# A change to a kernel

A Trainium2 kernel in raw Bass. Each change is traced through the code before it is run; then its result is given, and at the end why.

## The inputs

From the reference program:

~~~python
kernel_name = 'mk_audio_tower_d1_tok_audfeat512_r4_019199'
~~~

The reference program's inputs, by name, type and shape:

~~~text
x: float32 [128, 125, 128]
L0_tok_Wf: float32 [128, 128]
L0_tok_bf: float32 [128]
L0_tok_Wi: float32 [128, 128]
L0_tok_bi: float32 [128]
L0_tok_Wh: float32 [128, 128]
L0_tok_bh: float32 [128]
L0_attn_mask: bool [512, 512]
L0_attn_padding_mask: bool [4, 512]
L0_attn_wq: float32 [128, 128]
L0_attn_bq: float32 [128]
L0_attn_wk: float32 [128, 128]
L0_attn_bk: float32 [128]
L0_attn_wv: float32 [128, 128]
L0_attn_bv: float32 [128]
L0_attn_wg: float32 [128, 128]
L0_attn_bg: float32 [128]
L0_attn_wo: float32 [128, 128]
L0_attn_bo: float32 [128]
L0_attn_fc1_w: float32 [512, 128]
L0_attn_fc1_b: float32 [512]
L0_attn_fc2_w: float32 [128, 512]
L0_attn_fc2_b: float32 [128]
L0_attn_ln_ffn_g: float32 [512]
L0_attn_ln_ffn_b: float32 [512]
L0_attn_n0_g: float32 [128]
L0_attn_n0_b: float32 [128]
L0_attn_n1_g: float32 [128]
L0_attn_n1_b: float32 [128]
L0_ffn_router_w: float32 [64, 128]
L0_ffn_bias: float32 [64]
L0_ffn_shared_w_gate: float32 [2, 64, 128]
L0_ffn_shared_w_up: float32 [2, 64, 128]
L0_ffn_shared_w_down: float32 [2, 128, 64]
L0_ffn_w_gate: float32 [64, 64, 128]
L0_ffn_w_up: float32 [64, 64, 128]
L0_ffn_w_down: float32 [64, 128, 64]
~~~

## The kernel

This version passes the check below. Parts that the changes do not touch are left out, as marked.

~~~python
import concourse.bass as bass
from concourse import mybir
from contextlib import ExitStack
SEQS, T_IN, D = 128, 125, 128
T = T_IN + 1
GS = 4
GROUPS = SEQS // GS
N = GS * T
HEADS, KD = 8, 16
FC = 4
E, F = 64, 64
PAIRS = E // 2 + 1
# ... lines 13 to 36 stand in the diff
    fp32, f32r = mybir.dt.float32, mybir.dt.float32r
    bf16, fp16 = mybir.dt.bfloat16, mybir.dt.float16
# ... lines 39 to 41 left out
    with ctx:
# ... lines 43 to 46 left out
        def sem(name):
            return ctx.enter_context(nc.semaphore(name))
        whi = sb("whi", [128, 3, PAIRS * 128], f32r)
        wlo = sb("wlo", [128, 3, PAIRS * 128], f32r)
# ... lines 51 to 61 left out
        dmt = sb("dmt", [T, HEADS, T])
        dsum = sb("dsum", [T, HEADS])
        bdm = sb("bdm", [D, D])
        hm = sb("hm", [D, HEADS])
        keepm = sb("keepm", [D, N])
        before = sb("before", [T, T], bf16)
        all1 = sb("all1", [T, T], bf16)
        ones = sb("ones", [T, 1])
        mhalf = sb("mhalf", [T, GS * HEADS])
# ... lines 71 to 77 left out
        col = {n: cols[:, i:i + 1] for i, n in enumerate(
            ["bf", "bi", "bh", "bq", "bg", "bo", "n0_g", "n0_b", "n1_g", "n1_b", "fc2_b"])}
# ... lines 80 to 84 left out
        h0 = sb("h0", [D, N])
        bds = sb("bds", [D, GS * HEADS])
        a_small = sb("a_small", [T, 6, GS * HEADS])
# ... lines 88 to 90 left out
        b_sq = sb("b_sq", [D, 2, N])
        b_x1 = sb("b_x1", [D, N])
        b_mix = sb("b_mix", [D, N])
        hb = sb("hb", [D, N])
# ... lines 95 to 100 left out
        xh = sb("xh", [D, 2, N], f32r)
        xl = sb("xl", [D, 2, N], f32r)
        h1 = sb("h1", [D, 2, N])
# ... lines 104 to 111 left out
        FA = [bank("FA0"), bank("FA1")]
        FB = bank("FB")
        consts_in = sem("consts_in")
        stage_in = [sem(f"stage_in{i}") for i in range(FC)]
        setup_act, setup_dve, setup_pool, setup_pe = sem("setup_act"), sem("setup_dve"), sem("setup_pool"), sem("setup_pe")
        x_in, out_done = sem("x_in"), sem("out_done")
        a_pe, a_act, a_dve, a_pool = sem("a_pe"), sem("a_act"), sem("a_dve"), sem("a_pool")
        b_pe, b_act, b_dve, b_pool = sem("b_pe"), sem("b_act"), sem("b_dve"), sem("b_pool")
        gate_done, up_done, spread_done, down_done = sem("gate_done"), sem("up_done"), sem("spread_done"), sem("down_done")
        silu_done, prod_done, h_done = sem("silu_done"), sem("prod_done"), sem("h_done")
        hh_done, hl_done, out_ready = sem("hh_done"), sem("hl_done"), sem("out_ready")
        block = ctx.enter_context(nc.Block())
        def seqs(t, lo=0):
            return t.rearrange("p (s t) -> p s t", t=T)[:, :, lo:T]
        tile = [ar[:, i, 0:N] for i in range(8)]
        zv = [FA[0][:, 0:GS * T_IN], FA[1][:, 0:GS * T_IN]]
        zs = [v.rearrange("p (s t) -> p s t", t=T_IN) for v in zv]
        body = lambda t: seqs(t, 1)
# ... lines 130 to 132 left out
        osq = ar[0:T, 1, :]
        heads = lambda t: t.rearrange("p (g k) -> p g k", k=KD)
        over_heads = lambda t: t.unsqueeze(2).to_broadcast([T, GS * HEADS, KD])
# ... lines 136 to 141 left out
        router_out = FB[0:T, 0:GS * E].rearrange("p (s e) -> p s e", e=E)
        chunks = [(k, c, min(512, PAIRS * 128 - c)) for k in range(3) for c in range(0, PAIRS * 128, 512)]
        const_loads = [
# ... lines 145 to 152 left out
            (cols[:, 6:7], w["n0_g"]), (cols[:, 7:8], w["n0_b"]), (cols[:, 8:9], w["n1_g"]), (cols[:, 9:10], w["n1_b"]),
            (cols[:, 10:11], w["fc2_b"]), (wfc1[:, :], w["fc1"]), (wfc2[:, :, :], w["fc2"]), (bfc1[:, :], w["fc1_b"]),
            (lng[:, :], w["lng"]), (lnb[:, :], w["lnb"]), (jmat[:, :], w["jmat"]), (wrt[:, :], w["router"]),
            (brt[:, :], w["rbias"].to_broadcast([T, E])), (before[:, :], w["before"]), (all1[:, :], w["all1"]),
            (pick[:, :], w["pick"]),
# ... lines 158 to 173 stand in the diff
            return g * SHARED
        @block.sync
        def _(sp):
# ... lines 177 to 179 left out
            for n, (k, c, width) in enumerate(chunks):
                if n >= FC:
                    sp.wait_ge(setup_act, n - FC + 1)
                    sp.wait_ge(setup_pool, n - FC + 1)
                sp.dma_start(ff[:, n % FC, 0:width], w["experts"][:, k, c:c + width]).then_inc(stage_in[n % FC], 16)
# ... lines 185 to 204 stand in the diff
            mm = nc.tensor.matmul
            def one_pass(outp, lhs, rhs, start=True, stop=True):
# ... lines 207 to 209 left out
            def variance(dst, sq, n, start=True, stop=True):
                for s in range(GS):
                    last = mm(dst[0:T, s:s + 1], sq[:, s * T:(s + 1) * T], nth[:, n:n + 1], start=start and s == 0,
                              stop=stop and s == GS - 1, skip_group_check=True)
                return last
            def spread(dst, rs):
                for s in range(GS):
                    last = mm(dst[:, s * T:(s + 1) * T], rs[:, s:s + 1].to_broadcast([T, 128]), ident[:, :],
                              start=True, stop=True, is_transpose=True)
                return last
            def stage_a(p, a):
                if p == 0:
                    pe.wait_ge(x_in, 16 * (a + 1))
                    if from_group(a, 1):
# ... lines 224 to 260 stand in the diff
                           start=s == 0, stop=False, skip_group_check=True)
                    for h in range(HEADS):
                        mm(FA[0][0:T, :].rearrange("p (s c) -> p s c", c=D)[:, :, h * KD:(h + 1) * KD], dmt[:, h, :],
                           kv[:, :, D + h * KD:D + (h + 1) * KD], start=False, stop=h == HEADS - 1, skip_group_check=True)
                    for s in range(GS):
# ... lines 266 to 277 stand in the diff
                if p == 0:
                    pe.wait_ge(a_dve, did(A_DVE, "r", b))
                    if from_group(b, 1):
# ... lines 281 to 293 stand in the diff
                        mm(FB[:, 0:N], wfc1[:, j * D:(j + 1) * D], b_x1[:, :], start=True, stop=True).then_inc(b_pe, 1)
                if p == 11:
                    pe.wait_ge(b_dve, did(B_DVE, "hs2", b))
                    mm(FB[:, 0:N], jmat[:, :], b_mix[:, :], start=True, stop=True).then_inc(b_pe, 1)
                if p == 13:
                    pe.wait_ge(b_act, did(B_ACT, "fsq1", b))
                    pe.wait_ge(b_dve, did(B_DVE, "c_3", b))
                    variance(FB, b_sq[:, 0, :], 1, start=True, stop=False)
                    variance(FB, b_sq[:, 1, :], 1, start=False, stop=False).then_inc(b_pe, 1)
                if p == 14:
# ... lines 304 to 341 stand in the diff
                        for earlier in range(s):
                            last = mm(FB[0:T, s * E:(s + 1) * E], all1[:, :], mask[:, earlier, :], start=first, stop=False,
                                      skip_group_check=True)
                            first = False
                        if s < GS:
                            last = mm(FB[0:T, s * E:(s + 1) * E], before[:, :], mask[:, s, :], start=first, stop=False,
# ... lines 348 to 354 stand in the diff
                    last.then_inc(b_pe, 1)
            def product(dst, kind, p, hi, lo, start, stop):
                cs = slice(p * 128, (p + 1) * 128)
# ... lines 358 to 360 left out
            def down(p, g, n, buf):
                pe.wait_ge(hl_done, n + 1)
# ... lines 363 to 373 stand in the diff
                            pe.wait_ge(b_pool, did(B_POOL, "xl", g))
                        if from_group(g, 1) or p >= 2:
                            pe.wait_ge(silu_done, n - 1)
                        product(PG[b2], 0, p, xh[:, par, :], xl[:, par, :], True, True).then_inc(gate_done, 1)
                        if p >= 1:
                            pe.wait_ge(prod_done, routed_before(g) + p)
                        elif from_group(g, 1):
                            pe.wait_ge(h_done, n)
                        product(PU, 1, p, xh[:, par, :], xl[:, par, :], True, True).then_inc(up_done, 1)
                        if p != SHARED:
                            if p == 0:
                                pe.wait_ge(b_dve, did(B_DVE, "gt_lo", g))
                            if from_group(g, 1) or p >= 1:
                                pe.wait_ge(h_done, n)
                            mm(PB[:, 0:N], pick[:, p * 128:(p + 1) * 128], gt[:, :], start=True, stop=True)\
                                .then_inc(spread_done, 1)
                        if p >= LAG:
# ... lines 391 to 400 stand in the diff
                last = mm(FB[:, 0:1], wfc2[:, j, :], lnb[:, j:j + 1], start=j == 0, stop=j == FC - 1)
# ... lines 402 to 405 left out
            pipeline(pe, one)
            for p in range(PAIRS - LAG, PAIRS):
                n = (GROUPS - 1) * PAIRS + p
                down(p, GROUPS - 1, n, n % 2)
# ... lines 410 to 485 stand in the diff
                act.wait_ge(h_done, n + 1)
# ... lines 487 to 497 stand in the diff
                        if p == 1 and from_group(g, 1):
                            act.wait_ge(h_done, n - 1)
# ... lines 500 to 511 stand in the diff
            act.wait_ge(consts_in, CONSTS)
            act.wait_ge(setup_dve, 7)
            pipeline(act, one)
            n = GROUPS * PAIRS - 1
            split_h(n, n % 2, True)
        @block.gpsimd
        def _(pool):
# ... lines 519 to 544 stand in the diff
                        if from_group(g, 1) or p >= 2:
# ... lines 546 to 555 stand in the diff
                                   whi[:, k, c:c + width].bitcast(fp32), ALU.subtract).then_inc(setup_pool, 1)
            pool.wait_ge(setup_dve, 7)
            pipeline(pool, one)
        @block.vector
        def _(dve):
            tt, ts, stt = dve.tensor_tensor, dve.tensor_scalar, dve.scalar_tensor_tensor
            add, sub, mul = ALU.add, ALU.subtract, ALU.mult
            def stage_a(p, a):
# ... lines 564 to 662 stand in the diff
                    after("den1")
                    stt(a_small[:, 3, :], a_small[:, 3, :], -1.0, a_small[:, 3, :], mul, ALU.max).then_inc(a_dve, 1)
                    after("den2")
# ... lines 666 to 682 stand in the diff
                    stt(r_t[:, :], FA[1][:, 0:N], col["bo"], tile[2], add, add).then_inc(a_dve, 1)
            def stage_b(p, b, par):
                def after(step):
                    dve.wait_ge(b_dve, did(B_DVE, step, b))
                def var_eps(i, pe_step, eps):
                    dve.wait_ge(b_pe, did(B_PE, pe_step, b))
# ... lines 689 to 700 stand in the diff
                    tt(b_mix[:, :], b_mix[:, :], ff_tile[2], add).then_inc(b_dve, 1)
                    after("hs1")
                    tt(b_mix[:, :], b_mix[:, :], ff_tile[3], add).then_inc(b_dve, 1)
                if p in (11, 12):
                    dve.wait_ge(b_pe, did(B_PE, "mean", b))
                    for j in (2 * (p - 11), 2 * (p - 11) + 1):
# ... lines 707 to 732 stand in the diff
                    dve.memset(carrier[:, 0:1], 0.0)
                    for s in range(GS):
                        last = dve.max(top[:, s, :], lg[:, s, 0:E])
# ... lines 736 to 742 stand in the diff
                        last = dve.match_replace(matched[:, s, :], top[:, s, :], lg[:, s, :], -BIG)
                    last.then_inc(b_dve, 1)
# ... lines 745 to 757 stand in the diff
                    after("keep")
                    tt(nrun[:, :], nrun[:, :], FB[0:T, GS * E:(GS + 1) * E], sub).then_inc(b_dve, 1)
# ... lines 760 to 764 left out
                    after("gk")
# ... lines 766 to 772 stand in the diff
                    dve.tensor_copy(gt[:, :], FB[:, 0:N]).then_inc(b_dve, 1)
                    after("gt_hi")
                    tt(gt[E:2 * E, :], FB[E:2 * E, 0:N], gt[E:2 * E, :], sub).then_inc(b_dve, 1)
# ... lines 776 to 786 stand in the diff
                        dve.wait_ge(up_done, n + 1)
                        if p != SHARED:
                            if from_group(g, 1) or p >= 1:
                                dve.wait_ge(h_done, n)
                            tt(t_t[:, :], s_t[:, b2, :], PU[:, 0:N], mul).then_inc(prod_done, 1)
                            dve.wait_ge(prod_done, routed_before(g) + p + 1)
                            dve.wait_ge(spread_done, routed_before(g) + p + 1)
                            if from_group(g, 1) or p >= 2:
                                dve.wait_ge(hl_done, n - 1)
                            tt(h_t[:, b2, :], t_t[:, :], PB[:, 0:N], mul).then_inc(h_done, 1)
                        else:
                            dve.wait_ge(hl_done, n - 1)
# ... lines 799 to 808 stand in the diff
            dve.memset(h0[:, :], 0.5).then_inc(setup_dve, 4)
# ... lines 810 to 819 left out
            tt(cb[:, :], FB[:, 0:1], col["fc2_b"], add).then_inc(setup_dve, 1)
            dve.wait_ge(setup_dve, SETUP_DVE + 1)
            pipeline(dve, one)
            finish(GROUPS - 1, (GROUPS - 1) % 2)
def kernel(**inputs):
# ... lines 825 to 833 left out
    experts = np.empty((128, 3, PAIRS * 128), f32)
    for kind, (routed, shared) in enumerate((("w_gate", "shared_w_gate"), ("w_up", "shared_w_up"))):
# ... lines 836 to 842 left out
    decay = np.log(f32(1) - f32(2) ** (f32(-5) - np.arange(HEADS, dtype=f32))).astype(f32)
    dm = np.where(diff[None] >= 0, np.exp(diff[None] * decay[:, None, None]), 0).astype(f32)
# ... lines 845 to 850 left out
    arrays = {
# ... lines 852 to 860 left out
        "n1_g": column(i["L0_attn_n1_g"]), "n1_b": column(i["L0_attn_n1_b"]),
# ... lines 862 to 869 left out
        "hm": np.where(head[:, None] == np.arange(HEADS)[None, :], scale, 0).astype(f32),
# ... lines 871 to 881 left out
~~~

## The check

Each version is built for the chip and then run in the instruction-level simulator with its race detector on. The run must end, and the outputs must be finite and agree with the reference within bounds. A version can fail by a data race, a semaphore race, a deadlock, NaN or inf, wrong values, a read of memory that it has not written, or a refusal by the build. The simulator fills memory that was never written with NaN and refuses most reads of bytes that still belong to an earlier tile.

## Change 1, to the kernel above

~~~diff
--- before.py
+++ after.py
@@ -13,24 +13,27 @@
 SHARED = PAIRS - 1
 TOP_K = 6
 CAPACITY = SEQS * T * TOP_K * 2 // E
+SHIFT = 0
 LAG = 2
 BIG = 3.0e38
 A_PE = ["zf_zi", "zh", "center", "var", "spread", "kv", "qg", "outer", "mix", "turn", "wo"]
-A_ACT = ["zf", "zi", "zh", "abs", "exps", "c", "sq", "q", "g", "osq"]
+A_ACT = ["zf", "zi", "zh", "abs", "exps", "sq", "c", "q", "g", "osq"]
 A_DVE = ["mf", "mi", "mh", "n2", "d", "e", "m", "nd", "rd", "mr", "dm", "em",
          "ti", "tf", "pp", "pn", "a", "b", "den", "pd", "r1", "r2", "mv1", "mv2", "val", "s", "h1", "h2", "h3", "h",
          "ve", "src", "kv", "bd", "bds", "mu", "oc", "den1", "den2", "den3", "den4", "ovar", "ove", "on", "og", "r"]
-A_POOL = ["rs", "ors"]
+A_POOL = ["rs", "ors0", "ors1", "ors2", "ors3"]
 B_PE = ["center0", "var0", "spread0", "fc1_0", "fc1_1", "fc1_2", "fc1_3", "mean", "var1a", "var1b", "spread1", "fc2",
         "center2", "var2", "spread2", "center3", "var3", "spread3", "router", "rank", "turn"]
-B_ACT = ["c0", "sq0", "hb", "hp0", "hp1", "hp2", "hp3", "gelu", "fsq0", "fsq1", "fsq2", "fsq3", "rsb",
-         "c2", "sq2", "c3", "sq3", "xh", "exp"]
+B_ACT = ["sq0", "c0", "hb", "hp0", "hp1", "hp2", "hp3", "gelu", "fsq0", "fsq1", "fsq2", "fsq3", "rsb",
+         "sq2", "c2", "sq3", "c3", "xh", "exp"]
 B_DVE = ["ve0", "t0", "x1", "hs0", "hs1", "hs2", "c_0", "c_1", "c_2", "c_3", "ve1", "r2a", "r2",
          "ve2", "y", "h1", "ve3", "xf", "lg", "top", "big", "match", "mask", "shift",
          "z", "em", "sum", "keep", "nrun", "tot", "inv", "gk", "gate", "gt_hi", "gt_lo"]
 B_POOL = ["rs0", "rs1", "rs2", "rs3", "xl"]
 def did(steps, step, g):
     return g * len(steps) + steps.index(step) + 1
+def real(g):
+    return 0 <= g < GROUPS if isinstance(g, int) else True
 def from_group(g, n):
     return g >= n if isinstance(g, int) else True
 def audio_tower_kernel(nc, x, w, out):
@@ -158,16 +161,16 @@
         ]
         CONSTS = 16 * len(const_loads)
         SETUP_DVE = 8
-        def pipeline(eng, body):
-            body(-2, False, False, True)
-            body(-1, False, True, True)
-            body(0, True, True, True)
-            with eng.Fori(1, GROUPS - 3, 2) as g:
-                body(g, True, True, True, 1)
-                body(g + 1, True, True, True, 0)
-            body(GROUPS - 3, True, True, True)
-            body(GROUPS - 2, True, True, False)
-            body(GROUPS - 1, True, False, False)
+        def pipeline(eng, one):
+            for g in range(-3, 1):
+                one(g, g % 2)
+            with eng.Fori(0, GROUPS // 2 - 2) as pair_of_groups:
+                one(pair_of_groups * 2 + 1, 1)
+                one(pair_of_groups * 2 + 2, 0)
+            for g in range(GROUPS - 3, GROUPS):
+                one(g, g % 2)
+        def a_part(p, g):
+            return (p - SHIFT, g + 3) if p >= SHIFT else (p - SHIFT + PAIRS, g + 2)
         def pairs_before(g):
             return g * PAIRS
         def routed_before(g):
@@ -185,20 +188,16 @@
             def load_x(a):
                 sp.wait_ge(a_pe, did(A_PE, "zh", a - 1))
                 sp.dma_start(xin[:, :], x[:, bass.ds(a * GS, GS), :].rearrange("p s t -> p (s t)")).then_inc(x_in, 16)
-            def store(g):
+            def store(g, par):
                 sp.wait_ge(out_ready, g + 1)
-                par = sp_par[0]
                 sp.dma_start(out[:, bass.ds(g * N, N)], h1[:, par, :]).then_inc(out_done, 16)
-            sp_par = [0]
-            def one(g, moe, stage_b, stage_a, par=None):
-                if stage_a and from_group(g, -1):
-                    load_x(g + 2)
-                if moe and from_group(g, 1):
-                    sp_par[0] = (1 - par) if par is not None else (g - 1) % 2
-                    store(g - 1)
+            def one(g, par):
+                if real(g - 1):
+                    store(g - 1, 1 - par)
+                if real(g + 3) and from_group(g + 3, 1):
+                    load_x(g + 3)
             pipeline(sp, one)
-            sp_par[0] = (GROUPS - 1) % 2
-            store(GROUPS - 1)
+            store(GROUPS - 1, (GROUPS - 1) % 2)
             sp.wait_ge(out_done, 16 * GROUPS)
         @block.tensor
         def _(pe):
@@ -224,37 +223,37 @@
                         pe.wait_ge(a_dve, did(A_DVE, "r", a - 1))
                     mm(zv[0], wtok[:, 0, :], xin[:, :], start=True, stop=True)
                     mm(zv[1], wtok[:, 1, :], xin[:, :], start=True, stop=True).then_inc(a_pe, 1)
-                if p == 2:
+                if p == 1:
                     pe.wait_ge(a_act, did(A_ACT, "zf", a))
                     mm(zv[0], wtok[:, 2, :], xin[:, :], start=True, stop=True).then_inc(a_pe, 1)
-                if p == 17:
+                if p == 16:
                     pe.wait_ge(a_dve, did(A_DVE, "h", a))
                     pe.wait_ge(a_act, did(A_ACT, "zh", a))
                     center(FA[0], h0[:, :]).then_inc(a_pe, 1)
-                if p == 18:
+                if p == 17:
                     pe.wait_ge(a_act, did(A_ACT, "sq", a))
                     variance(FA[1], tile[1], 0).then_inc(a_pe, 1)
-                if p == 20:
+                if p == 18:
                     pe.wait_ge(a_pool, did(A_POOL, "rs", a))
                     spread(FA[0], a_small[:, 1, 0:GS]).then_inc(a_pe, 1)
-                if p == 21:
+                if p == 19:
                     pe.wait_ge(a_dve, did(A_DVE, "src", a))
                     for s in range(GS):
                         last = mm(FA[s // 2][0:T, (s % 2) * 2 * D:(s % 2 + 1) * 2 * D], tile[2][:, s * T:(s + 1) * T],
                                   wkv[:, :], start=True, stop=True)
                     last.then_inc(a_pe, 1)
-                if p == 22:
+                if p == 20:
                     pe.wait_ge(a_dve, did(A_DVE, "kv", a))
                     mm(FA[0][:, 0:N], wqgo[:, 0, :], tile[2], start=True, stop=True)
                     mm(FA[1][:, 0:N], wqgo[:, 1, :], tile[2], start=True, stop=True).then_inc(a_pe, 1)
-                if p == 23:
+                if p == 21:
                     pe.wait_ge(a_act, did(A_ACT, "g", a))
                     for s in range(GS):
                         mm(FA[0][:, s * D:(s + 1) * D], kv[:, s, 0:D], kv[:, s, D:2 * D], start=True, stop=True)
                     for s in range(GS):
                         last = mm(FA[1][:, s:s + 1], kv[:, s, 0:D], ones[:, :], start=True, stop=True)
                     last.then_inc(a_pe, 1)
-                if p == 24:
+                if p == 22:
                     pe.wait_ge(a_dve, did(A_DVE, "bds", a))
                     for s in range(GS):
                         mm(FA[0][0:T, s * D:(s + 1) * D], tile[6][:, s * T:(s + 1) * T], bdv[:, s, :],
@@ -266,12 +265,12 @@
                         last = mm(FA[1][0:T, s * HEADS:(s + 1) * HEADS], tile[6][:, s * T:(s + 1) * T],
                                   bds[:, s * HEADS:(s + 1) * HEADS], start=True, stop=True)
                     last.then_inc(a_pe, 1)
-                if p == 30:
+                if p == 28:
                     pe.wait_ge(a_dve, did(A_DVE, "on", a))
                     for s in range(GS):
                         last = nc.tensor.transpose(FA[0][:, s * T:(s + 1) * T], oc[:, s * D:(s + 1) * D], ident[:, :])
                     last.then_inc(a_pe, 1)
-                if p == 31:
+                if p == 29:
                     pe.wait_ge(a_dve, did(A_DVE, "og", a))
                     mm(FA[1][:, 0:N], wqgo[:, 2, :], tile[1], start=True, stop=True).then_inc(a_pe, 1)
             def stage_b(p, b, par):
@@ -281,13 +280,13 @@
                         pe.wait_ge(b_dve, did(B_DVE, "gt_lo", b - 1))
                     center(FB, r_t[:, :]).then_inc(b_pe, 1)
                 if p == 1:
-                    pe.wait_ge(b_act, did(B_ACT, "sq0", b))
+                    pe.wait_ge(b_act, did(B_ACT, "c0", b))
                     variance(FB, b_sq[:, 0, :], 0).then_inc(b_pe, 1)
-                if p == 3:
+                if p == 2:
                     pe.wait_ge(b_pool, did(B_POOL, "rs0", b))
                     spread(FB, b_small[:, 1, 0:GS]).then_inc(b_pe, 1)
                 for j in range(FC):
-                    if p == 4 + j:
+                    if p == 3 + j:
                         pe.wait_ge(b_dve, did(B_DVE, "x1", b))
                         if j:
                             pe.wait_ge(b_act, did(B_ACT, f"hp{j - 1}", b))
@@ -304,38 +303,38 @@
                     pe.wait_ge(b_act, did(B_ACT, "fsq3", b))
                     variance(FB, b_sq[:, 0, :], 1, start=False, stop=False)
                     variance(FB, b_sq[:, 1, :], 1, start=False, stop=True).then_inc(b_pe, 1)
-                if p == 16:
+                if p == 15:
                     pe.wait_ge(b_pool, did(B_POOL, "rs1", b))
                     spread(FB, b_small[:, 3, 0:GS]).then_inc(b_pe, 1)
-                if p == 17:
+                if p == 16:
                     pe.wait_ge(b_act, did(B_ACT, "rsb", b))
                     for j in range(FC):
                         last = mm(FB[:, 0:N], wfc2[:, j, :], ff_tile[j], start=j == 0, stop=j == FC - 1)
                     last.then_inc(b_pe, 1)
-                if p == 18:
+                if p == 17:
                     pe.wait_ge(b_dve, did(B_DVE, "r2", b))
                     center(FB, b_mix[:, :]).then_inc(b_pe, 1)
+                if p == 18:
+                    pe.wait_ge(b_act, did(B_ACT, "c2", b))
+                    variance(FB, b_sq[:, 0, :], 0).then_inc(b_pe, 1)
                 if p == 19:
-                    pe.wait_ge(b_act, did(B_ACT, "sq2", b))
-                    variance(FB, b_sq[:, 0, :], 0).then_inc(b_pe, 1)
-                if p == 21:
                     pe.wait_ge(b_pool, did(B_POOL, "rs2", b))
                     spread(FB, b_small[:, 5, 0:GS]).then_inc(b_pe, 1)
-                if p == 22:
+                if p == 20:
                     pe.wait_ge(b_dve, did(B_DVE, "h1", b))
                     center(FB, h1[:, par, :]).then_inc(b_pe, 1)
-                if p == 23:
-                    pe.wait_ge(b_act, did(B_ACT, "sq3", b))
+                if p == 21:
+                    pe.wait_ge(b_act, did(B_ACT, "c3", b))
                     variance(FB, b_sq[:, 0, :], 0).then_inc(b_pe, 1)
-                if p == 25:
+                if p == 22:
                     pe.wait_ge(b_pool, did(B_POOL, "rs3", b))
                     spread(FB, b_small[:, 7, 0:GS]).then_inc(b_pe, 1)
-                if p == 27:
+                if p == 23:
                     pe.wait_ge(b_dve, did(B_DVE, "xf", b))
                     for s in range(GS):
                         last = mm(FB[0:T, s * E:(s + 1) * E], b_c[:, s * T:(s + 1) * T], wrt[:, :], start=True, stop=True)
                     last.then_inc(b_pe, 1)
-                if p == 28:
+                if p == 25:
                     pe.wait_ge(b_dve, did(B_DVE, "mask", b))
                     first = True
                     for s in range(GS + 1):
@@ -348,7 +347,7 @@
                                       skip_group_check=True)
                             first = False
                     last.then_inc(b_pe, 1)
-                if p == 31:
+                if p == 29:
                     pe.wait_ge(b_dve, did(B_DVE, "gate", b))
                     for s in range(GS):
                         last = nc.tensor.transpose(FB[:, s * T:(s + 1) * T], g2[:, s, :], ident[:, :])
@@ -363,11 +362,9 @@
                 if p == 0 and from_group(g, 1):
                     pe.wait_ge(out_ready, g)
                 product(ACC, 2, p, hh[:, buf, :], hl[:, buf, :], p == 0, p == SHARED).then_inc(down_done, 1)
-            def one(g, moe, with_b, with_a, par=None):
-                if par is None:
-                    par = g % 2
+            def one(g, par):
                 for p in range(PAIRS):
-                    if moe:
+                    if real(g):
                         n = pairs_before(g) + p
                         b2 = (par + p) % 2
                         if p == 0:
@@ -391,10 +388,11 @@
                             down(p - LAG, g, n - LAG, b2)
                         elif from_group(g, 1):
                             down(PAIRS + p - LAG, g - 1, n - LAG, b2)
-                    if with_b:
+                    if real(g + 1):
                         stage_b(p, g + 1, 1 - par)
-                    if with_a:
-                        stage_a(p, g + 2)
+                    q, a = a_part(p, g)
+                    if real(a):
+                        stage_a(q, a)
             pe.wait_ge(consts_in, CONSTS)
             pe.wait_ge(setup_dve, SETUP_DVE - 1)
             for j in range(FC):
@@ -410,76 +408,78 @@
         @block.scalar
         def _(act):
             go = nc.scalar.activation
-            def stage_a(p, a):
-                if p == 1:
+            def stage_a(p, early, a):
+                if p == 1 and early:
                     act.wait_ge(a_pe, did(A_PE, "zf_zi", a))
                     go(body(tile[0]), zs[0], ACT.Identity, bias=col["bf"]).then_inc(a_act, 1)
                     go(body(tile[1]), zs[1], ACT.Identity, bias=col["bi"]).then_inc(a_act, 1)
-                if p == 3:
+                if p == 2 and not early:
                     act.wait_ge(a_pe, did(A_PE, "zh", a))
                     go(body(tile[2]), zs[0], ACT.Identity, bias=col["bh"]).then_inc(a_act, 1)
+                if p == 3 and not early:
                     act.wait_ge(a_dve, did(A_DVE, "mi", a))
                     go(body(tile[0]), body(tile[0]), ACT.Abs)
                     go(body(tile[1]), body(tile[1]), ACT.Abs).then_inc(a_act, 1)
-                if p == 7:
+                if p == 6 and not early:
                     act.wait_ge(a_act, did(A_ACT, "abs", a))
                     act.wait_ge(a_dve, did(A_DVE, "em", a))
                     for t, sign in ((tile[0], -1.0), (tile[1], -1.0), (tile[5], 1.0), (tile[4], 1.0), (step_t[:, :], 1.0),
                                     (tile[7], 1.0), (tile[3], -1.0), (tile[2], 1.0)):
                         last = go(body(t), body(t), ACT.Exp, scale=sign)
                     last.then_inc(a_act, 1)
-                if p == 18:
+                if p == 17 and early:
                     act.wait_ge(a_pe, did(A_PE, "center", a))
+                    go(tile[1], FA[0][:, 0:N], ACT.Square).then_inc(a_act, 1)
                     go(tile[0], FA[0][:, 0:N], ACT.Copy).then_inc(a_act, 1)
-                    go(tile[1], FA[0][:, 0:N], ACT.Square).then_inc(a_act, 1)
-                if p == 23:
+                if p == 21 and early:
                     act.wait_ge(a_pe, did(A_PE, "qg", a))
                     go(tile[6], FA[0][:, 0:N], ACT.Identity, bias=col["bq"]).then_inc(a_act, 1)
                     go(tile[7], FA[1][:, 0:N], ACT.Silu, bias=col["bg"]).then_inc(a_act, 1)
-                if p == 26:
+                if p == 23 and not early:
                     act.wait_ge(a_dve, did(A_DVE, "oc", a))
                     go(osq, oc, ACT.Square).then_inc(a_act, 1)
             def center_square(pe_step, b):
                 act.wait_ge(b_pe, did(B_PE, pe_step, b))
+                go(b_sq[:, 0, :], FB[:, 0:N], ACT.Square).then_inc(b_act, 1)
                 go(b_c[:, :], FB[:, 0:N], ACT.Copy).then_inc(b_act, 1)
-                go(b_sq[:, 0, :], FB[:, 0:N], ACT.Square).then_inc(b_act, 1)
-            def stage_b(p, b, par):
-                if p == 1:
+            def stage_b(p, early, b, par):
+                if p == 1 and early:
                     center_square("center0", b)
+                if p == 2 and not early:
                     if from_group(b, 1):
                         act.wait_ge(b_dve, did(B_DVE, "h1", b - 1))
                     go(hb[:, :], h0[:, :], ACT.Identity, bias=col["n1_b"]).then_inc(b_act, 1)
                 for j in range(FC):
-                    if p == 5 + j:
+                    if p == 4 + j and early:
                         act.wait_ge(b_pe, did(B_PE, f"fc1_{j}", b))
                         go(ff_tile[j], FB[:, 0:N], ACT.Identity, bias=bfc1[:, j:j + 1]).then_inc(b_act, 1)
-                if p == 9:
+                if p == 8 and not early:
                     act.wait_ge(b_act, did(B_ACT, "hp3", b))
                     for j in range(FC):
                         last = go(ff_tile[j], ff_tile[j], ACT.Gelu)
                     last.then_inc(b_act, 1)
-                if p == 12:
+                if p == 12 and not early:
                     for j in (0, 1):
                         act.wait_ge(b_dve, did(B_DVE, f"c_{j}", b))
                         go(b_sq[:, j, :], ff_tile[j], ACT.Square).then_inc(b_act, 1)
-                if p == 13:
+                if p == 14 and early:
                     act.wait_ge(b_pe, did(B_PE, "var1a", b))
                     for j in (2, 3):
                         act.wait_ge(b_dve, did(B_DVE, f"c_{j}", b))
                         go(b_sq[:, j - 2, :], ff_tile[j], ACT.Square).then_inc(b_act, 1)
-                if p == 17:
+                if p == 16 and early:
                     act.wait_ge(b_pe, did(B_PE, "spread1", b))
                     go(b_mix[:, :], FB[:, 0:N], ACT.Copy).then_inc(b_act, 1)
-                if p == 19:
+                if p == 18 and early:
                     center_square("center2", b)
-                if p == 23:
+                if p == 21 and early:
                     center_square("center3", b)
-                if p == 26:
+                if p == 23 and not early:
                     act.wait_ge(b_dve, did(B_DVE, "xf", b))
                     if from_group(b, 2):
                         act.wait_ge(up_done, pairs_before(b - 1))
                     go(xh[:, par, :], b_c[:, :], ACT.Copy).then_inc(b_act, 1)
-                if p == 29:
+                if p == 25 and not early:
                     act.wait_ge(b_dve, did(B_DVE, "shift", b))
                     go(ee, ee, ACT.Exp).then_inc(b_act, 1)
             def split_h(n, buf, has_down):
@@ -487,11 +487,9 @@
                 if has_down:
                     act.wait_ge(down_done, n - 1)
                 go(hh[:, buf, :], h_t[:, buf, :], ACT.Copy).then_inc(hh_done, 1)
-            def one(g, moe, with_b, with_a, par=None):
-                if par is None:
-                    par = g % 2
+            def one(g, par):
                 for p in range(PAIRS):
-                    if moe:
+                    if real(g):
                         n = pairs_before(g) + p
                         b2 = (par + p) % 2
                         act.wait_ge(gate_done, n + 1)
@@ -500,12 +498,17 @@
                         elif p != 1 and (from_group(g, 1) or p >= 2):
                             act.wait_ge(prod_done, routed_before(g) + p - 1)
                         go(s_t[:, b2, :], PG[b2][:, 0:N], ACT.Silu).then_inc(silu_done, 1)
-                        if from_group(g, 1) or p >= 1:
-                            split_h(n - 1, 1 - b2, from_group(g, 1) or p >= 3)
-                    if with_b:
-                        stage_b(p, g + 1, 1 - par)
-                    if with_a:
-                        stage_a(p, g + 2)
+                    q, a = a_part(p, g)
+                    if real(g + 1):
+                        stage_b(p, True, g + 1, 1 - par)
+                    if real(a):
+                        stage_a(q, True, a)
+                    if real(g) and (from_group(g, 1) or p >= 1):
+                        split_h(n - 1, 1 - b2, from_group(g, 1) or p >= 3)
+                    if real(g + 1):
+                        stage_b(p, False, g + 1, 1 - par)
+                    if real(a):
+                        stage_a(q, False, a)
             for n, (k, c, width) in enumerate(chunks):
                 act.wait_ge(stage_in[n % FC], 16 * (n // FC + 1))
                 go(whi[:, k, c:c + width], ff[:, n % FC, 0:width], ACT.Copy).then_inc(setup_act, 1)
@@ -519,26 +522,26 @@
             def power(sem_done, dst, src, width):
                 pool.tensor_tensor(dst, src, mhalf[:, 0:width], ALU.pow).then_inc(sem_done, 1)
             def stage_a(p, a):
-                if p == 19:
+                if p == 16:
                     pool.wait_ge(a_dve, did(A_DVE, "ve", a))
                     power(a_pool, a_small[:, 1, 0:GS], a_small[:, 0, 0:GS], GS)
-                if p == 27:
-                    pool.wait_ge(a_dve, did(A_DVE, "ove", a))
-                    power(a_pool, a_small[:, 5, :], a_small[:, 4, :], GS * HEADS)
+                for i in range(GS):
+                    if p == 23 + i:
+                        pool.wait_ge(a_dve, did(A_DVE, "ove", a))
+                        hs = slice(i * HEADS, (i + 1) * HEADS)
+                        power(a_pool, a_small[:, 5, hs], a_small[:, 4, hs], HEADS)
             def stage_b(p, b, par):
-                for i, at in enumerate((2, 15, 20, 24)):
+                for i, at in enumerate((0, 13, 17, 20)):
                     if p == at:
                         pool.wait_ge(b_dve, did(B_DVE, f"ve{i}", b))
                         power(b_pool, b_small[:, 2 * i + 1, 0:GS], b_small[:, 2 * i, 0:GS], GS)
-                if p == 26:
+                if p == 22:
                     pool.wait_ge(b_act, did(B_ACT, "xh", b))
                     pool.tensor_tensor(xl[:, par, :], b_c[:, :], xh[:, par, :].bitcast(fp32), ALU.subtract)\
                         .then_inc(b_pool, 1)
-            def one(g, moe, with_b, with_a, par=None):
-                if par is None:
-                    par = g % 2
+            def one(g, par):
                 for p in range(PAIRS):
-                    if moe:
+                    if real(g):
                         n = pairs_before(g) + p
                         b2 = (par + p) % 2
                         pool.wait_ge(hh_done, n + 1)
@@ -546,10 +549,11 @@
                             pool.wait_ge(down_done, n - 1)
                         pool.tensor_tensor(hl[:, b2, :], h_t[:, b2, :], hh[:, b2, :].bitcast(fp32), ALU.subtract)\
                             .then_inc(hl_done, 1)
-                    if with_b:
+                    if real(g + 1):
                         stage_b(p, g + 1, 1 - par)
-                    if with_a:
-                        stage_a(p, g + 2)
+                    q, a = a_part(p, g)
+                    if real(a):
+                        stage_a(q, a)
             for n, (k, c, width) in enumerate(chunks):
                 pool.wait_ge(setup_act, n + 1)
                 pool.tensor_tensor(wlo[:, k, c:c + width], ff[:, n % FC, 0:width],
@@ -564,99 +568,99 @@
                 def after(step):
                     dve.wait_ge(a_dve, did(A_DVE, step, a))
                 B = [body(t) for t in tile]
-                if p == 2:
+                if p == 1:
                     dve.wait_ge(a_act, did(A_ACT, "zf", a))
                     ts(B[3], B[0], 0.0, None, ALU.min).then_inc(a_dve, 1)
                     dve.wait_ge(a_act, did(A_ACT, "zi", a))
                     ts(B[4], B[1], 0.0, None, ALU.min).then_inc(a_dve, 1)
-                if p == 3:
+                if p == 2:
                     dve.wait_ge(a_act, did(A_ACT, "zh", a))
                     ts(B[5], B[2], 0.0, None, ALU.min).then_inc(a_dve, 1)
                     ts(B[6], B[2], 0.0, 2.0, ALU.max, mul).then_inc(a_dve, 1)
-                if p == 4:
+                if p == 3:
                     after("mi")
                     tt(B[3], B[4], B[3], sub).then_inc(a_dve, 1)
                     after("d")
                     tt(body(e_t[:, :]), B[3], B[5], add).then_inc(a_dve, 1)
-                if p == 5:
+                if p == 4:
                     after("e")
                     dve.tensor_tensor_scan(tile[4], keepm[:, :], e_t[:, :], 0.0, mul, ALU.max).then_inc(a_dve, 1)
                     after("n2")
                     ts(B[2], B[3], 0.0, None, ALU.min).then_inc(a_dve, 1)
                     after("nd")
                     ts(B[3], B[3], 0.0, None, ALU.max).then_inc(a_dve, 1)
-                if p == 6:
+                if p == 5:
                     after("rd")
                     tt(B[7], B[4], B[3], sub).then_inc(a_dve, 1)
                     tt(body(step_t[:, :]), seqs(tile[4])[:, :, 0:T_IN], B[4], sub).then_inc(a_dve, 1)
                     after("dm")
                     tt(B[4], body(e_t[:, :]), B[4], sub).then_inc(a_dve, 1)
-                if p == 8:
+                if p == 7:
                     dve.wait_ge(a_act, did(A_ACT, "exps", a))
                     ts(B[1], B[1], 1.0, None, add).then_inc(a_dve, 1)
                     ts(B[0], B[0], 1.0, None, add).then_inc(a_dve, 1)
                     after("ti")
                     stt(B[5], B[5], 1.0, B[1], add, mul).then_inc(a_dve, 1)
-                if p == 9:
+                if p == 8:
                     after("tf")
                     stt(B[6], B[6], 1.0, B[0], add, mul).then_inc(a_dve, 1)
                     tt(B[3], B[3], B[1], mul).then_inc(a_dve, 1)
-                if p == 10:
+                if p == 9:
                     tt(B[2], B[2], B[0], mul).then_inc(a_dve, 1)
                     after("b")
                     tt(B[3], B[3], B[2], add).then_inc(a_dve, 1)
                     after("den")
                     tt(B[2], B[3], B[5], mul).then_inc(a_dve, 1)
-                if p in (11, 12):
+                if p in (10, 11):
                     after("pd")
-                    half = B[2][:, (p - 11) * 2:(p - 11) * 2 + 2, :]
+                    half = B[2][:, (p - 10) * 2:(p - 10) * 2 + 2, :]
                     dve.reciprocal(half, half).then_inc(a_dve, 1)
-                if p == 13:
+                if p == 12:
                     after("r2")
                     tt(B[6], B[6], B[2], mul).then_inc(a_dve, 1)
                     after("mv1")
                     tt(B[6], B[6], B[3], mul).then_inc(a_dve, 1)
-                if p == 14:
+                if p == 13:
                     after("mv2")
                     tt(body(val_t[:, :]), B[6], B[4], mul).then_inc(a_dve, 1)
                     after("val")
                     dve.tensor_tensor_scan(tile[0], step_t[:, :], val_t[:, :], 0.0, mul, add).then_inc(a_dve, 1)
-                if p == 15:
+                if p == 14:
                     after("s")
                     tt(B[7], B[7], B[0], mul).then_inc(a_dve, 1)
                     after("h1")
                     tt(B[7], B[7], B[1], mul).then_inc(a_dve, 1)
-                if p == 16:
+                if p == 15:
                     after("h2")
                     tt(B[7], B[7], B[2], mul).then_inc(a_dve, 1)
                     after("h3")
                     if from_group(a, 1):
                         dve.wait_ge(b_act, did(B_ACT, "hb", a - 1))
                     tt(body(h0[:, :]), B[7], B[5], mul).then_inc(a_dve, 1)
-                if p == 18:
+                if p == 17:
                     dve.wait_ge(a_pe, did(A_PE, "var", a))
                     ts(a_small[:, 0, 0:GS], FA[1][0:T, 0:GS], 1e-5, None, add).then_inc(a_dve, 1)
-                if p == 20:
+                if p == 18:
                     dve.wait_ge(a_pe, did(A_PE, "spread", a))
                     tt(tile[2], tile[0], FA[0][:, 0:N], mul).then_inc(a_dve, 1)
-                if p == 21:
+                if p == 19:
                     dve.wait_ge(a_pe, did(A_PE, "kv", a))
                     bias2 = bkv[:, :].unsqueeze(1).to_broadcast([T, 2, 2 * D])
                     for i in (0, 1):
                         last = tt(kv[:, 2 * i:2 * i + 2, :], FA[i][0:T, :].rearrange("p (s c) -> p s c", c=2 * D), bias2, add)
                     last.then_inc(a_dve, 1)
-                if p == 23:
+                if p == 21:
                     dve.wait_ge(a_pe, did(A_PE, "outer", a))
                     tt(bdv, FA[0][:, :].rearrange("p (s c) -> p s c", c=D),
                        bdm[:, :].unsqueeze(1).to_broadcast([D, GS, D]), mul).then_inc(a_dve, 1)
                     tt(bds[:, :].rearrange("p (s h) -> p s h", h=HEADS), FA[1][:, 0:GS].unsqueeze(2).to_broadcast([D, GS, HEADS]),
                        hm[:, :].unsqueeze(1).to_broadcast([D, GS, HEADS]), mul).then_inc(a_dve, 1)
-                if p == 24:
+                if p == 22:
                     dve.wait_ge(a_pe, did(A_PE, "mix", a))
                     dve.tensor_reduce(a_small[:, 2, :], heads(FA[0][0:T, :]), AX, add).then_inc(a_dve, 1)
                     after("mu")
                     stt(heads(oc), over_heads(a_small[:, 2, :]), -1.0 / KD, heads(FA[0][0:T, :]), mul, add).then_inc(a_dve, 1)
-                if p == 25:
+                if p == 23:
                     tt(a_small[:, 3, :].rearrange("p (s h) -> p s h", h=HEADS),
                        FA[1][0:T, 0:GS * HEADS].rearrange("p (s h) -> p s h", h=HEADS),
                        dsum[:, :].unsqueeze(1).to_broadcast([T, GS, HEADS]), add).then_inc(a_dve, 1)
@@ -666,17 +670,17 @@
                     ts(a_small[:, 3, :], a_small[:, 3, :], 1.0, None, ALU.max).then_inc(a_dve, 1)
                     after("den3")
                     stt(a_small[:, 3, :], a_small[:, 3, :], 1e-6, a_small[:, 3, :], mul, mul).then_inc(a_dve, 1)
-                if p == 26:
+                if p == 24:
                     dve.wait_ge(a_act, did(A_ACT, "osq", a))
                     dve.tensor_reduce(a_small[:, 2, :], heads(osq), AX, add).then_inc(a_dve, 1)
                     after("ovar")
                     stt(a_small[:, 4, :], a_small[:, 2, :], 1.0 / KD, a_small[:, 3, :], mul, add).then_inc(a_dve, 1)
-                if p == 30:
-                    dve.wait_ge(a_pool, did(A_POOL, "ors", a))
+                if p == 28:
+                    dve.wait_ge(a_pool, did(A_POOL, "ors3", a))
                     tt(heads(oc), heads(oc), over_heads(a_small[:, 5, :]), mul).then_inc(a_dve, 1)
                     dve.wait_ge(a_pe, did(A_PE, "turn", a))
                     tt(tile[1], tile[7], FA[0][:, 0:N], mul).then_inc(a_dve, 1)
-                if p == 32:
+                if p == 30:
                     dve.wait_ge(a_pe, did(A_PE, "wo", a))
                     if from_group(a, 1):
                         dve.wait_ge(b_pe, did(B_PE, "center0", a - 1))
@@ -689,12 +693,12 @@
                     ts(b_small[:, 2 * i, 0:GS], FB[0:T, 0:GS], eps, None, add).then_inc(b_dve, 1)
                 if p == 1:
                     var_eps(0, "var0", 1e-5)
-                if p == 3:
+                if p == 2:
                     dve.wait_ge(b_pe, did(B_PE, "spread0", b))
                     tt(b_x1[:, :], b_c[:, :], FB[:, 0:N], mul).then_inc(b_dve, 1)
                     after("t0")
                     ts(b_x1[:, :], b_x1[:, :], col["n0_g"], col["n0_b"], mul, add).then_inc(b_dve, 1)
-                if p == 10:
+                if p == 9:
                     dve.wait_ge(b_act, did(B_ACT, "gelu", b))
                     tt(b_mix[:, :], ff_tile[0], ff_tile[1], add).then_inc(b_dve, 1)
                     after("hs0")
@@ -707,26 +711,26 @@
                         tt(ff_tile[j], ff_tile[j], FB[:, 0:N], sub).then_inc(b_dve, 1)
                 if p == 14:
                     var_eps(1, "var1b", 1e-6)
-                if p == 17:
+                if p == 16:
                     dve.wait_ge(b_pe, did(B_PE, "fc2", b))
                     tt(b_mix[:, :], b_mix[:, :], FB[:, 0:N], mul).then_inc(b_dve, 1)
                     after("r2a")
                     stt(b_mix[:, :], b_mix[:, :], cb[:, :], b_x1[:, :], add, add).then_inc(b_dve, 1)
+                if p == 18:
+                    var_eps(2, "var2", 1e-5)
                 if p == 19:
-                    var_eps(2, "var2", 1e-5)
-                if p == 21:
                     dve.wait_ge(b_pe, did(B_PE, "spread2", b))
                     tt(b_x1[:, :], b_c[:, :], FB[:, 0:N], mul).then_inc(b_dve, 1)
                     after("y")
                     if from_group(b, 2):
                         dve.wait_ge(out_done, 16 * (b - 1))
                     stt(h1[:, par, :], b_x1[:, :], col["n1_g"], hb[:, :], mul, add).then_inc(b_dve, 1)
-                if p == 23:
+                if p == 21:
                     var_eps(3, "var3", 1e-5)
-                if p == 25:
+                if p == 22:
                     dve.wait_ge(b_pe, did(B_PE, "spread3", b))
                     tt(b_c[:, :], b_c[:, :], FB[:, 0:N], mul).then_inc(b_dve, 1)
-                if p == 27:
+                if p == 23:
                     dve.wait_ge(b_pe, did(B_PE, "router", b))
                     tt(lg[:, :, 0:E], router_out, brt[:, :].unsqueeze(1).to_broadcast([T, GS, E]), add).then_inc(b_dve, 1)
                     after("lg")
@@ -736,7 +740,7 @@
                     last.then_inc(b_dve, 1)
                     after("top")
                     dve.memset(top[:, :, TOP_K:8], BIG).then_inc(b_dve, 1)
-                if p == 28:
+                if p == 24:
                     after("big")
                     dve.memset(carrier[:, 1:2], 0.0)
                     for s in range(GS):
@@ -745,13 +749,13 @@
                     after("match")
                     tt(mask[:, :, :], matched[:, :, 0:E], lg[:, :, 0:E], ALU.not_equal).then_inc(b_dve, 1)
                     tt(ee, lg[:, :, 0:E], per_seq(top[:, :, 0]), sub).then_inc(b_dve, 1)
-                if p == 29:
+                if p == 26:
                     dve.wait_ge(b_act, did(B_ACT, "exp", b))
                     dve.tensor_reduce(b_small[:, 0, 4:8], ee, AX, add).then_inc(b_dve, 1)
                     tt(gk, ee, mask[:, :, :], mul).then_inc(b_dve, 1)
                     after("em")
                     dve.tensor_reduce(b_small[:, 1, 4:8], gk, AX, add).then_inc(b_dve, 1)
-                if p == 30:
+                if p == 27:
                     dve.wait_ge(b_pe, did(B_PE, "rank", b))
                     stt(ee, router_out, float(CAPACITY), nrun[:, :].unsqueeze(1).to_broadcast([T, GS, E]), sub, ALU.is_lt)\
                         .then_inc(b_dve, 1)
@@ -766,7 +770,7 @@
                     for half in (0, 1):
                         last = tt(g2[:, :, half * E:(half + 1) * E], gk, per_seq(b_small[:, 3, 4:8]), mul)
                     last.then_inc(b_dve, 1)
-                if p == 32:
+                if p == 31:
                     dve.wait_ge(b_pe, did(B_PE, "turn", b))
                     if from_group(b, 1):
                         dve.wait_ge(spread_done, b * SHARED)
@@ -776,11 +780,9 @@
             def finish(g, par):
                 dve.wait_ge(down_done, pairs_before(g + 1))
                 tt(h1[:, par, :], h1[:, par, :], ACC[:, 0:N], add).then_inc(out_ready, 1)
-            def one(g, moe, with_b, with_a, par=None):
-                if par is None:
-                    par = g % 2
+            def one(g, par):
                 for p in range(PAIRS):
-                    if moe:
+                    if real(g):
                         n = pairs_before(g) + p
                         b2 = (par + p) % 2
                         dve.wait_ge(silu_done, n + 1)
@@ -799,10 +801,11 @@
                             stt(h_t[:, b2, :], s_t[:, b2, :], 0.5, PU[:, 0:N], mul, mul).then_inc(h_done, 1)
                         if p == LAG - 1 and from_group(g, 1):
                             finish(g - 1, 1 - par)
-                    if with_b:
+                    if real(g + 1):
                         stage_b(p, g + 1, 1 - par)
-                    if with_a:
-                        stage_a(p, g + 2)
+                    q, a = a_part(p, g)
+                    if real(a):
+                        stage_a(q, a)
             dve.memset(e_t[:, :], 0.0)
             dve.memset(step_t[:, :], 0.0)
             dve.memset(val_t[:, :], 0.5)
~~~

### Trace

1. Hunks in order.
- Constants: `SHIFT = 0`; `A_ACT` and `B_ACT` put each "sq" before its "c"; `A_POOL` grows to five steps; new `real`.
- `pipeline`: g runs -3..31; new `a_part`.
- SP: `store(g, par)`; `load_x(g + 3)` after the store; `x_in`, `out_ready`, `xin`, `h1`.
- PE `stage_a`: slots move earlier; waits unchanged; FA0, FA1.
- PE `stage_b`: slots move; the variances on FB wait on "c0", "c2", "c3".
- PE `one`: `real` and `a_part`.
- ACT: Square before Copy; early and late halves around `split_h`.
- Pool: slots move; the `ors` power is cut into four slices of `a_small[:, 5, :]`.
- DVE: slots move; "on" waits on "ors3".

2. Loop and indices. GROUPS = 32, PAIRS = 33, SHARED = 32. The prologue covers g = -3..0. `Fori(0, 14)` gives g = 1..28 (last trip 13: 27 and 28). The tail is `range(29, 32)`. Parity 1 goes to odd g, which matches `g % 2`. With `SHIFT = 0`, `a_part` returns (p, g+3). In the loop, a reaches 31 and b reaches 29, so `real` returning True for a register is right. In the tail, g = 29 gives a = 32, which is skipped. `from_group` returns True in the loop: the smallest b there is 2 and the smallest a is 4, so every guard holds.

3. What the new distance does. Before, stage A of group a ran in trip a-2 and stage B of group a in trip a-1. Now stage A of a runs in trip a-3, and stage B of a still runs in trip a-1. Trip -3 holds A(0), trip -2 holds A(1), trip -1 holds B(0) and A(2). Stage A hands `h0` and `r_t` to stage B, and neither has a parity index (`h0 = sb("h0", [D, N])`, `r_t[:, :]`). So A(1) must not overwrite them before B(0) has read them. Two waits guard this. The question is whether those waits can still be met.

4. Trip -3, run by hand for A(0), where `from_group(0, 1)` is false.
- PE p=0 waits `x_in` ≥ 16. The first load lies in lines 177 to 179, which are left out; the new `one` skips a = 0 just as the old one did.
- The order of producers holds in each queue: ACT zf, zi (p1), zh (p2), abs (p3), exps (p6), sq, c (p17), q, g (p21), osq (p23).
- DVE "ve" (p17) waits PE "var" (p17), which waits ACT "sq" (p17), which waits PE "center" (p16).
- Pool "rs" at p16 waits "ve". Behind it Pool has only the `ors` powers queued in this trip, so it blocks harmlessly.
- Pool ors0..3 at p23..26 wait "ove" (DVE p24), and DVE p28 waits `a_pool` ≥ 5.
No cycle appears, and A(0) runs to "r".

5. Does the Square/Copy swap race in A(0)? ACT now writes `tile[1]` (Square, a_act = 6), then `tile[0]` (Copy of FA0, a_act = 7). PE still has `pe.wait_ge(a_act, did(A_ACT, "sq", a))`, which is 6. The chain that follows is PE var, DVE ve, Pool rs, then PE `spread(FA[0], ...)`, which overwrites FA0, then DVE `tt(tile[2], tile[0], FA[0][:, 0:N], mul)`.
- In the old list "sq" was 7 and came after the Copy, so it covered the Copy.
- Now the spread at p18 waits only on "rs", and DVE p18 waits only on "spread". No printed wait reaches a_act ≥ 7 until PE p21 waits "g" (9).
- The Copy's read of FA0 against the spread's write of FA0 therefore has no semaphore path. Neither has the Copy's write of `tile[0]` against the DVE read at p18.
- Stage B was moved to wait on "c0", "c2", "c3", the later of each pair. Stage A was not.
The Trainium skill, "PSUM — Partial Sum Buffer", says two engines on one bank and quadrant at once raise a collision error and that PSUM must be guarded by bank with semaphores. This pair is unordered.

6. Is that point reached before anything blocks? All of it lies in trip -3. PE p18 needs Pool "rs", which needs DVE "ve" in the same trip, and step 4 showed these all complete. The setup waits come earlier and are unchanged. The unordered pair executes in the first trip on every schedule.

7. Trip -2, A(1), with `real(g + 1)` false for b = -1.
- DVE p15: `dve.wait_ge(b_act, did(B_ACT, "hb", a - 1))` is b_act ≥ 0·19 + 3 = 3.
- ACT increments `b_act` only in `stage_b(…, 0)`, which it reaches in trip -1.
- ACT must first finish trip -2. There, p17 has `act.wait_ge(a_pe, did(A_PE, "center", 1))` = 14.
- PE "center" at p16 waits `did(A_DVE, "h", 1)`, the increment of the very instruction that sits behind the DVE wait at p15.
DVE waits on ACT, ACT on PE, PE on DVE. This deadlock is certain, but it lies one trip after the pair in step 5.

8. The second guard. DVE p30 of A(1) waits `did(B_PE, "center0", 0)` = 1. PE could reach that in trip -1 p0, which waits "r" of group 0, already done. This guard alone would be met; it is never reached.

9. Remaining places.
- SP: trip -2 runs `load_x(1)` after `a_pe` ≥ 2, so `xin` is free. `store(g - 1, 1 - par)` reads the parity of g-1.
- Pool slices: i = 0..3 cover columns 0..31 of `a_small[:, 5, :]` with `mhalf[:, 0:8]`. They are SBUF only, on the same partitions, and five increments match the five names in `A_POOL`.
- `osq` aliases `ar[0:T, 1, :]`. Its write at p23 follows "oc", far behind PE var's read of `tile[1]`.
- In stage B the variance writes FB after "c0" (2), which covers both FB readers. Stage B is never reached.
- No new buffer, and no new operand type that the build could refuse.

10. Weighing. Two faults stand, and both are independent of schedule. The missing order between the ACT Copy (FA0 read, `tile[0]` write) and the PE spread and DVE "src" is met in trip -3 at p18. The three-engine wait cycle is met in trip -2 at p15. The race detector is on and meets the first pair earlier. In timing the Copy probably ends before the spread, so the values would be right, but nothing orders the two. If the detector reported only at the end of a run, or the build found the cycle, the deadlock would show instead. The forecast is a data race on FA0 and `tile[0]` in group 0, with the deadlock second.

Verdict before the run: it fails with a data race (chance of passing: 2 in 100).

### Result

The version failed with a data race.

~~~text
PsumBankConflict: PSUM bank conflict (core 0): PE WRITE(FA0) and the earlier Activation READ(FA0) both use PSUM bank 5, partitions 0-31, and nothing orders them: the earlier instruction is Activation instruction #42 and engine PE is only synchronized with Activation instructions through #41.
Prior Instruction I-4543 : ACT Activation out=[dt.float32@ar_set:[[4096, 128], [1, 504]]] in=[dt.float32@FA0_set:[[512, 128], [1, 504]], 0, 1, 0] func=ActivationFunctionType.Copy  update:S[a_act]++1
Current Instruction I-261 :  PE Matmult wait:S[a_pool]>=1 out=[dt.float32@FA0_set:[[512, 128], [1, 126]]] in=[dt.float32@ident_set:[[126, 126], [1, 126]], dt.float32@a_small_set+32:[[192, 126], [0, 128]]] start_tensor_calc=True stop_tensor_calc=True is_transpose=True tile_size=(128, 128) tile_position=(0, 0) 
~~~

## Trying a fix

Step 5 found it: Activation #42 is the "c" Copy reading FA0, while PE waits only for "sq", #41, before I-261 overwrites FA0. PE must wait for "c". Step 7's cycle also needs cure: SHIFT = 21 puts "h" (p15) in slot 3, after "hb" in slot 2.

~~~diff
--- before.py
+++ after.py
@@ -14,5 +14,5 @@
 TOP_K = 6
 CAPACITY = SEQS * T * TOP_K * 2 // E
-SHIFT = 0
+SHIFT = 21
 LAG = 2
 BIG = 3.0e38
@@ -232,5 +232,5 @@
                     center(FA[0], h0[:, :]).then_inc(a_pe, 1)
                 if p == 17:
-                    pe.wait_ge(a_act, did(A_ACT, "sq", a))
+                    pe.wait_ge(a_act, did(A_ACT, "c", a))
                     variance(FA[1], tile[1], 0).then_inc(a_pe, 1)
                 if p == 18:
~~~

Waiting for "c" covers both Activation reads of FA0 and, through "var", "ve" and "rs", orders the spread and the read of `tile[0]`. With SHIFT at 21 "hb" precedes "h", "r" lands in slot 18 before its reader's trip, and `load_x` no longer sits behind a store that needs the stalled PE. The new risk is stage A wrapping across trips, or an alias in a left-out line; the printed waits carry both handovers, so a pass is likely. Chance of passing: 85 in 100.

The patched version passed the check.

The check confirms the two edits together, on no chip; neither edit ran alone. The wait cures the race but adds more order than needed: the variance reads `tile[1]`, not the Copy's output, so it need not wait for the Copy. The same wait before the `p == 18` spread would suffice. `SHIFT = 21` gives up 21 of the 33 slots gained; 20 already puts "h" level with "hb". The try's "PE waits only for "sq"" holds for Activation's work alone: the spread itself also waits for `a_pool`, and that chain goes back to the Square, not to the Copy.

## Why change 1 failed

The rule, from the check's bank test and the Trainium skill, "PSUM — Partial Sum Buffer", is that two engines touching one bank and quadrant need a semaphore between them. Before the change the later increment belonged to the Square, so one wait covered both readers.

A chip is exposed too. By that page an overlap raises `PSUM_COLLISION` and a colliding reader mostly gets wrong data. Only the time that three intervening steps take separates the two (not run).

The trace in hindsight. The forecast was right, and step 5 decided it; step 6 placed it in trip -3. Step 4 rested on left-out lines for the first `xin` load; the run reaching the spread settles that. The result also settles step 10's doubt: the conflict was reported before any hang. The deadlock of step 7 was not run by itself. It holds in the code, and the patched version lacks it by the shift.

Step 9 missed a further cycle: with `SHIFT = 0`, in trip 1, `load_x(4)` stands behind `store(0, 0)`. That store needs DVE's `finish` at p = 1, which needs PE's `down` at p = 1, while PE waits at p = 0 for that load. Step 8 judged A(1) alone. For A(2), in trip -1, the same guard cannot be met: PE's "center0" of group 1 waits for "gt_lo" of group 0, which DVE makes at p = 31, behind its own wait at p = 30. So the two faults that step 10 counts are not all. The shift removes both of these cycles too.

To carry over. When two instructions that raise one semaphore on one engine swap order, recheck every wait that named the formerly later one. Whatever overwrites what either one reads, or uses what either one writes, in PSUM or in SBUF, must still be ordered after that instruction. When a stage moves a trip earlier, check that each of its waits is met by work queued ahead of what it blocks.
